# A change to a kernel

A Trainium2 kernel in raw Bass. Each change is traced through the code before it is run; then its result is given, and at the end why.

## The inputs

From the reference program:

~~~python
kernel_name = 'mk_recurrent_d1_jaxref_r8_c8ed87'
_drawn_inputs = setup_inputs
def setup_inputs(seed: int=0):
    np.random.seed(seed)
    _w = jnp.asarray
    def _L0_attn_setup():
        import jax, jax.numpy as jnp
        import numpy as np
        EMBED = 512
        H = 32
        KV = 8
        D = EMBED // H
        REP = H // KV
        def _rope(t, cos, sin):
            t = t.reshape(*t.shape[:-1], 2, D // 2)
            t1, t2 = (t[..., 0, :], t[..., 1, :])
            return jnp.concatenate([t1 * cos - t2 * sin, t1 * sin + t2 * cos], axis=-1)
        key = jax.random.key(seed)
        ks = jax.random.split(key, 7)
        B, S = (1, 256)
        x = jax.random.normal(ks[0], (B, S, EMBED), dtype=jnp.float32)
        wq = jax.random.normal(ks[1], (EMBED, EMBED), dtype=jnp.float32) * 0.02
        bq = jax.random.normal(ks[2], (EMBED,), dtype=jnp.float32) * 0.02
        wk = jax.random.normal(ks[3], (EMBED, KV * D), dtype=jnp.float32) * 0.02
        bk = jax.random.normal(ks[4], (KV * D,), dtype=jnp.float32) * 0.02
        wv = jax.random.normal(ks[5], (EMBED, KV * D), dtype=jnp.float32) * 0.02
        bv = jax.random.normal(ks[6], (KV * D,), dtype=jnp.float32) * 0.02
        return {'x': x, 'wq': wq, 'bq': bq, 'wk': wk, 'bk': bk, 'wv': wv, 'bv': bv}
    _L0_attn_in = _L0_attn_setup()
    def _L0_ffn_setup():
        import jax, jax.numpy as jnp
        import numpy as np
        C_CLAMP = 0.5
        EPS = 1e-06
        key = jax.random.key(seed)
        ks = jax.random.split(key, 6)
        B_, S, D, O, R, E = (4, 256, 512, 512, 16, 8)
        x = jax.random.normal(ks[0], (B_, S, D), dtype=jnp.float32)
        W = jax.random.normal(ks[1], (O, D), dtype=jnp.float32) * (1.0 / np.sqrt(D))
        b = jax.random.normal(ks[2], (O,), dtype=jnp.float32) * 0.01
        A = jax.random.normal(ks[3], (E, D, R), dtype=jnp.float32) * (1.0 / np.sqrt(D))
        Bm = jax.random.normal(ks[4], (E, R, O), dtype=jnp.float32) * (1.0 / np.sqrt(R))
        p_scores = jax.random.uniform(ks[5], (E,), dtype=jnp.float32)
        return {'x': x, 'W': W, 'b': b, 'A': A, 'B': Bm, 'p_scores': p_scores}
    _L0_ffn_in = _L0_ffn_setup()
    _d = {'L0_attn_x': _L0_attn_in['x'], 'L0_attn_wq': _L0_attn_in['wq'], 'L0_attn_bq': _L0_attn_in['bq'], 'L0_attn_wk': _L0_attn_in['wk'], 'L0_attn_bk': _L0_attn_in['bk'], 'L0_attn_wv': _L0_attn_in['wv'], 'L0_attn_bv': _L0_attn_in['bv'], 'L0_ffn_W': _L0_ffn_in['W'], 'L0_ffn_b': _L0_ffn_in['b'], 'L0_ffn_A': _L0_ffn_in['A'], 'L0_ffn_B': _L0_ffn_in['B'], 'L0_ffn_p_scores': _L0_ffn_in['p_scores']}
    _x0 = _d['L0_attn_x']
    _d['L0_attn_x'] = jax.random.normal(jax.random.fold_in(jax.random.key(seed), 1), (1, 1024, 512), dtype=_x0.dtype)
    del _x0
    return _d
def setup_inputs(seed=0):
    import zlib
    import numpy as np
    out = dict(_drawn_inputs(seed))
    spreads = {}
    factors = {'L0_attn_wq': 8.0,
     'L0_attn_bq': 8.0,
     'L0_attn_wk': 8.0,
     'L0_attn_bk': 8.0,
     'L0_attn_wv': 4.183,
     'L0_ffn_W': 2.852,
     'L0_ffn_b': 25.559,
     'L0_ffn_A': 5.79,
     'L0_ffn_B': 5.755,
     'L0_ffn_p_scores': 8.0,
     'L0_attn_bv': 4.493}
    for name, (base, spread) in spreads.items():
        noise = np.random.default_rng([zlib.crc32(name.encode()), seed]).standard_normal(out[name].shape)
        drawn = base * np.exp(spread * noise) if base else spread * noise
        out[name] = jnp.asarray(drawn.astype(out[name].dtype))
    for name, factor in factors.items():
        out[name] = (out[name] * factor).astype(out[name].dtype)
    return out
~~~

## The kernel

This version passes the check below. Parts that the changes do not touch are left out, as marked.

~~~python
from contextlib import ExitStack
import numpy as np
import concourse.bass as bass
from concourse import mybir
from concourse.alu_op_type import AluOpType as ALU
F32 = mybir.dt.float32
BF16 = mybir.dt.bfloat16
F32R = mybir.dt.float32r
ACT = mybir.ActivationFunctionType
AX = mybir.AxisListType
P = 128
S = 1024
E = 512
H, KV = 32, 8
D = E // H
REP = H // KV
NT = S // P
NE = E // P
HALF = S // 2
TH = NT // 2
CHUNKS = H // KV
RANK = 128
PARTS, PART_BUFS = 2, 3
Q_SLOTS = (0, 0, 1)
K_SLOTS = (0, 1, 0)
ROWS = 64
KR = D * len(Q_SLOTS)
KM = KR + 2
SLOT_DMAS = 2 * len(Q_SLOTS)
VC = 32
PB = 4
ROW_ORDER = [j // 2 + (D // 2) * (j % 2) for j in range(D)]
PARTNER = [i ^ 4 for i in range(32)]
C_CLAMP, EPS_LN, EPS_M = 0.5, 1e-5, 1e-6
PJ = ([("xT", t, "act") for t in range(4)]
      + [("k", 0, "dve"), ("xT", 4, "act"), ("xT", 5, "act"), ("q", (0, 0), "dve"), ("xT", 6, "act"), ("xT", 7, "act"),
         ("k", 1, "dve"), ("q", (0, 1), "dve"), ("v", 0, "dve"), ("v", 1, "dve")])
MIXED = [("q", (1, 0), 0), ("q", (1, 1), 3), ("u", 0, 4), ("q", (2, 0), 3), ("u", 1, 4), ("q", (2, 1), 3), ("z", 0, 3),
         ("q", (3, 0), 2), ("z", 1, 3), ("q", (3, 1), 2), ("z", 2, 3), ("z", 3, 2)]
for _kind, _i, _rows in MIXED:
    if _kind == "z":
        PJ += [("m", _i, "act")]
    PJ += [(_kind, _i, "act" if _kind == "u" else "dve")]
    if (_kind, _i) == ("z", 1):
        PJ += [("max0", 0, "act")]
PJ_AT = {(kind, i): n for n, (kind, i, _) in enumerate(PJ)}
def emptied(n):
    who = PJ[n][2]
    return who, sum(w == who for _, _, w in PJ[:n + 1])
ST_PER, SM_PER = 66, 34
MAX1_SLOT, MAX0_SLOT = 2, 10
OUT1_SLOT, OUT0_SLOT = 3, 11
LAG = 2
def st_score(g, s, h):
    return ST_PER * g + 4 * s + h + (s >= MAX1_SLOT) + (s >= MAX0_SLOT)
def st_max1(g):
    return ST_PER * g + 4 * MAX1_SLOT
def st_max0(g):
    return ST_PER * g + 4 * MAX0_SLOT + 1
def sm_base(g):
    return 31 + SM_PER * g
def sm_score(g, e, first=False):
    return sm_base(g) + e + (1 if e >= 2 * OUT1_SLOT else 0) + (1 if e >= 2 * OUT0_SLOT else 0) \
        + (1 if first and e < 2 * OUT1_SLOT else 0)
def sm_out1(g):
    return sm_base(g) + 2 * OUT1_SLOT
def sm_out0(g):
    return sm_base(g) + 2 * OUT0_SLOT + 1
LAST = KV - 1
SM_LAST = {what: sm_base(LAST) + i for i, what in enumerate((4, "out1", 5, 6, 7, "out0", "tail"))}
LATE_UNITS = {0: [(4, 0), (4, 1)], 1: [(4, 2), (4, 3), (4, NE)], 3: [(5, 0), (5, 1)], 4: [(5, 2), (5, 3)],
              5: [(5, NE), (6, 0)], 6: [(6, 1), (6, 2)], 7: [(6, 3), (6, NE)], 8: [(7, 0)],
              9: [(7, 1), (7, 2)], 10: [(7, 3), (7, NE)]}
def build(nc, x, wq, wk, wv, biases, bv, wT, b, A, B, p_sc, cosT, sinT, ident, identb, ones, out):
    ctx = ExitStack()
    with ctx:
        def sb(name, shape, dt=F32):
            return ctx.enter_context(nc.sbuf_tensor(name, shape, dt))
        def sem(name):
            return ctx.enter_context(nc.semaphore(name))
        x_sb = sb("x_sb", [P, NT, E])
        n_parts = PART_BUFS * PARTS * HALF
        arena = sb("arena", [P, n_parts + 2 * HALF * 2 + NE * E + 2 * S])
        probs = arena[:, 0:PB * REP * HALF].rearrange("p (b h n) -> p b h n", b=PB, h=REP)
        def piece(start, *shape):
            letters = "abcd"[:len(shape)]
            return arena[:, start:start + int(np.prod(shape))].rearrange(
                f"p ({' '.join(letters)}) -> p {' '.join(letters)}", **dict(zip(letters, shape)))
        wq_sb = piece(0, NE, E)
        tables = piece(NE * E, 2, S)
        rot = piece(NE * E + 2 * S, 2, HALF)
        swp = piece(NE * E + 2 * S + 2 * HALF, 2, HALF)
        parts_at = NE * E + 2 * S + 4 * HALF
        parts = arena[:, parts_at:parts_at + n_parts].rearrange(
            "p (b k n) -> p b k n", b=PART_BUFS, k=PARTS)
# ... lines 96 to 109 left out
        qA = sb("qA", [P, 2, KV // 2, REP, HALF], F32R)
        kA = sb("kA", [P, KV // 2, S], F32R)
# ... lines 112 to 119 left out
        vg = sb("vg", [P, 2, NT, VC])
# ... lines 121 to 134 left out
        maxT = sb("maxT", [32, 2, P], F32R)
        rsum = sb("rsum", [P, TH * REP])
        sm = ctx.enter_context(nc.psum_tensor("sm", [P, 2, S], F32))
        st = ctx.enter_context(nc.psum_tensor("st", [P, 3, HALF], F32))
        oT = ctx.enter_context(nc.psum_tensor("oT", [P, HALF], F32))
        def pj(n):
            return oT[:, :] if n % 4 == 3 else st[:, n % 4, :]
# ... lines 142 to 157 left out
        st_full, st_free = sem("st_full"), sem("st_free")
        max_hi, max_parts, max_in = sem("max_hi"), sem("max_parts"), sem("max_in")
        v_ready, pv_done = sem("v_ready"), sem("pv_done")
        heads_out, sums_inv, heads_scaled, heads_gated, group_done = (sem(n) for n in (
            "heads_out", "sums_inv", "heads_scaled", "heads_gated", "group_done"))
# ... lines 163 to 165 left out
        def dense(t):
            return z_sb[:, t, :] if t < TH else late_gate[:, t - TH, :]
        LATE = (KV - 1) * REP * D
        def load_tables(queue, odd):
            rows = slice(odd * ROWS, (odd + 1) * ROWS)
            queue.dma_start(bias[rows, 0:CHUNKS, :], biases[:, 0:CHUNKS, :]
                            .rearrange("(d a h) c k -> a d h c k", a=2, h=REP)[odd]).then_inc(small_in, 16)
            queue.dma_start(bias[rows, CHUNKS, :], biases[:, CHUNKS, :]
                            .rearrange("(d h a) k -> a d h k", a=2, h=REP)[odd]).then_inc(small_in, 16)
            for to, table in ((cos_sb, cosT), (sin_sb, sinT)):
                queue.dma_start(to[rows, :],
                                table.rearrange("(d a h) n -> a d h n", a=2, h=REP)[odd]).then_inc(tab_in, 16)
        block = ctx.enter_context(nc.Block())
        @block.sync
        def _(sp):
# ... lines 181 to 192 left out
            sp.dma_start(b_sb[:, :], b.partition_broadcast(P)).then_inc(ffn_in, 16)
            def maxima_row(g, half):
                base = ROWS * (g % 2)
                sp.dma_start(qA[base + KR:base + KM, half, g // 2, :, :].bitcast(F32)
                             .rearrange("p h (r c) -> p (h r) c", c=P),
                             maxT[:, half, :].bitcast(F32)).then_inc(max_in, 16)
            sp.wait_ge(ones_set, 1)
            for n, (kind, i) in enumerate(halves):
# ... lines 201 to 215 left out
            for g in range(KV):
                sp.wait_ge(st_free, st_max1(g) + 1)
                sp.wait_ge(max_in, 16 * (2 * g + 1))
                maxima_row(g, 1)
                if g < LAST:
                    sp.wait_ge(st_free, st_max0(g) + 1)
                    sp.wait_ge(max_in, 16 * (2 * g + 2))
                    maxima_row(g + 1, 0)
            o_t = out.rearrange("(t p) n -> p t n", p=P)
# ... lines 225 to 232 left out
            sp.wait_ge(group_done, KV + 1)
            sp.dma_start(o_t[:, TH:NT, LATE:E], x_sb[:, TH:NT, LATE:E]).then_inc(stored, 16)
            sp.wait_ge(stored, 16 * (TH + 3))
        @block.gpsimd
        def _(pool):
            for n, v in enumerate((-0.5, 0.5, -1.0, 0.0)):
                pool.memset(consts[:, n:n + 1], v).then_inc(const_set, 1)
            pool.memset(vg[:, :, :, D + 1:VC], 0.0).then_inc(const_set, 1)
            pool.memset(vg[:, :, :, D:D + 1], 2.0).then_inc(const_set, 1)
            pool.memset(kA[:, :, :].bitcast(F32), 1.0).then_inc(ones_set, 1)
            pool.wait_ge(const_set, 6)
            def put_columns(k):
                for odd in range(2):
                    pool.tensor_copy(wq_rows[:, k, odd], wq_came[:, k, odd]).then_inc(wq_put, 1)
            for t in range(NT):
                pool.wait_ge(mean_var, t + 1)
                pool.tensor_scalar(mv[:, t, 1:2], mv[:, t, 1:2], EPS_LN, None, ALU.add).then_inc(eps_added, 1)
                pool.wait_ge(eps_added, t + 1)
                pool.tensor_tensor(rstd[:, t:t + 1], mv[:, t, 1:2], consts[:, 0:1], ALU.pow).then_inc(rstd_done, 1)
# ... lines 252 to 257 left out
            def rope_sum(n):
                pool.wait_ge(sin_mul, n + 1)
                pool.tensor_tensor(rot[:, n % 2, :], rot[:, n % 2, :], swp[:, n % 2, :], ALU.add).then_inc(rotated, 1)
            def low_part(n):
                pool.wait_ge(part1, n + 1)
                pool.tensor_tensor(parts[:, n % PART_BUFS, 1, :].bitcast(F32R), rot[:, n % 2, :],
                                   parts[:, n % PART_BUFS, 0, :], ALU.subtract).then_inc(part2, 1)
# ... lines 265 to 269 left out
            def split(n):
                rope_sum(n)
                low_part(n)
            def gamma(t):
# ... lines 274 to 276 left out
                pool.wait_ge(pow_step, 4 * t + 1)
                pool.tensor_scalar(gam[:, t, 1:2], gam[:, t, 1:2], EPS_M, None, ALU.add).then_inc(pow_step, 1)
                pool.wait_ge(pow_step, 4 * t + 2)
                pool.tensor_tensor(gam[:, t, 1:2], gam[:, t, 1:2], consts[:, 2:3], ALU.pow).then_inc(pow_step, 1)
# ... lines 281 to 283 left out
                pool.tensor_scalar(gam[:, t, 0:1], gam[:, t, 0:1], C_CLAMP, 1.0, ALU.mult,
                                   ALU.min).then_inc(gamma_done, 1)
            def maxima(half, count, filled, emptied_by):
                pool.wait_ge(sm_free, filled)
                if emptied_by is not None:
                    pool.wait_ge(*emptied_by)
                pool.tensor_tensor(maxp[:, half, 0:16], negmax[:, half, :], consts[:, 3:4].broadcast_to((P, 16)),
                                   ALU.add).then_inc(max_hi, 1)
                pool.wait_ge(max_hi, count)
                pool.tensor_tensor(maxp[:, half, 16:32], negmax[:, half, :], maxp[:, half, 0:16],
                                   ALU.subtract).then_inc(max_parts, 1)
            def group_values(g):
                cols = slice(g * D, (g + 1) * D)
                if g >= 2:
                    pool.wait_ge(pv_done, 16 * (g - 1))
                pool.tensor_tensor(vg[:, g % 2, :, 0:D], v_sb[:, :, cols],
                                   bv_sb[:, cols].unsqueeze(1).broadcast_to((P, NT, D)), ALU.add).then_inc(v_ready, 1)
            maxima(0, 1, 16, None)
            gamma(0)
            split(len(halves) - 2)
            gamma(1)
            split(len(halves) - 1)
            pool.wait_ge(pj_dve, emptied(PJ_AT["v", 1])[1])
            pool.wait_ge(wv_in, 32)
            group_values(0)
            gamma(2)
            gamma(3)
            maxima(1, 2, 32, None)
            def finish(g, half, n, gate_at):
                pool.wait_ge(heads_scaled, 2 * g + half + 1)
                cols = bass.ds(g * (REP * D), REP * D)
                ts = slice(half * TH, (half + 1) * TH)
                pool.tensor_tensor(gated[:, :, :], scaled[:, :, :], gate_at[:, :, cols],
                                   ALU.mult).then_inc(heads_gated, 1)
                pool.wait_ge(heads_gated, n + 1)
                pool.tensor_tensor(x_sb[:, ts, cols], x_sb[:, ts, cols], gated[:, :, :],
                                   ALU.add).then_inc(group_done, 1)
            def step(g, first=False):
                if not first:
                    group_values(g)
                maxima(0, 2 * g + 3, sm_score(g, 15) + 1,
                       (pj_full, PJ_AT["max0", 0] + 1) if first else (st_full, st_max0(g - 1) + 1))
                if first:
                    pool.wait_ge(gate_done, TH)
                finish(g, 0, g, z_sb)
                maxima(1, 2 * g + 4, sm_score(g, 31) + 1, (st_full, st_max1(g) + 1))
# ... lines 330 to 332 left out
            def add_late(t):
                pool.wait_ge(gate_done, t + 1)
                held = late_heads[:, t - TH, 0:LATE]
                pool.tensor_tensor(held, held, late_gate[:, t - TH, 0:LATE], ALU.mult).then_inc(late_scaled, 1)
                pool.wait_ge(late_scaled, t - TH + 1)
                pool.tensor_tensor(x_sb[:, t, 0:LATE], x_sb[:, t, 0:LATE], held, ALU.add).then_inc(late_added, 1)
# ... lines 339 to 349 left out
        def _(act):
# ... lines 351 to 354 left out
            for t in range(NT):
                act.wait_ge(pj_full, PJ_AT["xT", t] + 1)
                act.activation(xT[:, t // TH, :, t % TH * P:(t % TH + 1) * P],
                               pj(PJ_AT["xT", t]).rearrange("p (c n) -> p c n", c=NE), ACT.Copy).then_inc(pj_act, 1)
            def cast(n):
                act.wait_ge(rotated, n + 1)
                if n >= PART_BUFS:
                    act.wait_ge(stacked[n - PART_BUFS], 16 * SLOT_DMAS)
                act.activation(parts[:, n % PART_BUFS, 0, :].bitcast(F32R), rot[:, n % 2, :],
                               ACT.Copy).then_inc(part1, 1)
            for n in range(len(halves) - 2):
                cast(n)
# ... lines 367 to 373 left out
            def gate_tanh_of(t):
                act.wait_ge(gate_in, t + 1)
                act.activation(m_sb[:, t % 3, :], dense(t), ACT.Tanh, scale=0.5).then_inc(gate_tanh, 1)
            def squares(t):
                n = PJ_AT["m", t]
                act.wait_ge(pj_full, n + 1)
                if t >= 3:
                    act.wait_ge(gate_done, t - 2)
                if t >= 1:
                    act.wait_ge(norm_done, 2 * t)
                act.activation(junk[:, 1, :], pj(n), ACT.Square,
                               accum_out=norms[:, t, 1:2]).then_inc(norm_done, 1)
                act.activation(m_sb[:, t % 3, :], pj(n), ACT.Copy).then_inc(pj_act, 1)
                act.wait_ge(pj_dve, emptied(PJ_AT["z", t])[1])
                act.activation(junk[:, 0, :], z_sb[:, t, :], ACT.Square,
                               accum_out=norms[:, t, 0:1]).then_inc(norm_done, 1)
            squares(0)
            gate_tanh_of(0)
            cast(len(halves) - 2)
            squares(1)
            act.wait_ge(pj_full, PJ_AT["max0", 0] + 1)
            act.activation(maxT[:, 0, :], pj(PJ_AT["max0", 0]).bitcast(BF16)[0:32, 0:P], ACT.Copy).then_inc(pj_act, 1)
            gate_tanh_of(1)
            cast(len(halves) - 1)
            squares(2)
            squares(3)
            def evacuate(g, half, n, free):
                act.wait_ge(pv_done, 16 * g + 8 * (half + 1))
                if free is not None:
                    act.wait_ge(sm_full, free)
                act.activation(heads[:, half, :], oT[:, :], ACT.Copy).then_inc(heads_out, 1)
            def step(g, first=False, last=False):
                for s in range(16):
                    if s == MAX1_SLOT:
                        act.wait_ge(st_full, st_max1(g) + 1)
                        if not first:
                            act.wait_ge(max_in, 16 * 2 * g)
                        act.activation(maxT[:, 1, :], st[:, st_max1(0) % 3, :].bitcast(BF16)[0:32, 0:P],
                                       ACT.Copy).then_inc(st_free, 1)
                    if s == MAX0_SLOT and last:
                        pass
                    elif s == MAX0_SLOT:
                        act.wait_ge(st_full, st_max0(g) + 1)
                        act.wait_ge(max_in, 16 * (2 * g + 1))
                        act.activation(maxT[:, 0, :], st[:, st_max0(0) % 3, :].bitcast(BF16)[0:32, 0:P],
                                       ACT.Copy).then_inc(st_free, 1)
                    for h in range(REP):
                        late = 1 if last and s >= MAX0_SLOT else 0
                        act.wait_ge(st_full, st_score(g, s, h) + 1 - late)
                        if h == 0 and not (first and s < PB):
                            act.wait_ge(pv_done, 16 * g + s - PB + 1)
                        if first and h == 0 and s in (1, 2):
                            act.wait_ge(part2, len(halves))
                        if first and h == 0 and s == 3:
                            act.wait_ge(stacked[len(halves) - 1], 16 * SLOT_DMAS)
                        act.activation(probs[:, s % PB, h, :], st[:, (st_score(0, s, h) - late) % 3, :], ACT.Exp,
                                       scale=float(D) ** -0.5).then_inc(st_free, 1)
                        if first and (s, h) in ((1, 3), (3, 3)):
                            gate_tanh_of({1: 2, 3: 3}[s])
                        if last and (s, h) in ((3, 3), (7, 3), (10, 3), (15, 3)):
                            gate_tanh_of({3: 4, 7: 5, 10: 6, 15: 7}[s])
                        if s == LAG - 1 and h == 1 and not first:
                            evacuate(g - 1, 1, 2 * g - 1, sm_base(g - 1) + 2 * OUT1_SLOT + 1)
                        if s == 8 + LAG - 1 and h == 1:
                            evacuate(g, 0, 2 * g, None if first else sm_out0(g - 1) + 1)
            step(0, first=True)
            with act.Fori(1, LAST) as g:
                step(g)
            step(LAST, last=True)
            evacuate(LAST, 1, 2 * LAST + 1, SM_LAST["out1"] + 1)
        @block.vector
        def _(dve):
            def normalise(t):
                dve.wait_ge(rstd_done, t + 1)
                if t >= 2:
                    dve.wait_ge(pj_full, PJ_AT["xT", t - 2] + 1)
                dve.tensor_scalar(xn[:, t % 2, :], x_sb[:, t, :], mv[:, t, 0:1], rstd[:, t:t + 1],
                                  ALU.subtract, ALU.mult).then_inc(xn_done, 1)
            dve.memset(zeros, 0.0).then_inc(zeros_set, 1)
            for t in range(NT):
                dve.wait_ge(x_in[t], 16)
                dve.bn_stats(stats[:, t, :], x_sb[:, t, :]).then_inc(stats_done, 1)
# ... lines 456 to 479 left out
            for hh in range(2):
                e = PJ_AT["v", hh]
                dve.wait_ge(pj_full, e + 1)
                dve.tensor_copy(v_sb[:, hh * TH:(hh + 1) * TH, :],
                                pj(e).rearrange("p (t n) -> p t n", t=TH)).then_inc(pj_dve, 1)
            def row_max(n_full, bank, half, r, parts_done):
                dve.wait_ge(sm_full, n_full)
                if parts_done is not None:
                    dve.wait_ge(max_parts, parts_done)
                dve.tensor_reduce(negmax[:, half, r:r + 1], sm[:, bank, :], AX.X, ALU.max,
                                  negate=True).then_inc(sm_free, 1)
            def gate_sum(t):
                dve.wait_ge(gamma_done, t + 1)
                if t < TH:
                    dve.wait_ge(pj_act, emptied(PJ_AT["m", t])[1])
                dve.scalar_tensor_tensor(dense(t), m_sb[:, t % 3, :], gam[:, t, 0:1], dense(t),
                                         ALU.mult, ALU.add).then_inc(gate_in, 1)
            def gate(t):
                dve.wait_ge(gate_tanh, t + 1)
                dve.scalar_tensor_tensor(dense(t), m_sb[:, t % 3, :], 1.0, dense(t),
                                         ALU.add, ALU.mult).then_inc(gate_done, 1)
# ... lines 501 to 518 left out
            def scale_heads(n_full, bank, n, to, done):
                turned = sm[:, bank, 0:HALF].rearrange("p (t h c) -> p t h c", t=TH, h=REP)
                dve.wait_ge(sm_full, n_full)
                if done is not None:
                    dve.wait_ge(group_done, done)
                dve.reciprocal(rsum[:, :].rearrange("p (t h) -> p t h", t=TH), turned[:, :, :, D]).then_inc(sums_inv, 1)
                dve.wait_ge(sums_inv, n + 1)
                dve.tensor_tensor(to.rearrange("p t (h d) -> p t h d", h=REP), turned[:, :, :, 0:D],
                                  rsum[:, :].rearrange("p (t h) -> p t h", t=TH).unsqueeze(3)
                                  .broadcast_to((P, TH, REP, D)), ALU.mult).then_inc(heads_scaled, 1)
                dve.wait_ge(heads_scaled, n + 1)
                dve.sem_inc(sm_free, 1)
            def hold_heads(g, n_full, bank):
                scale_heads(n_full, bank, 2 * g + 1, late_heads[:, :, bass.ds(g * (REP * D), REP * D)], None)
            def step(g, first=False):
                for e in range(32):
                    if e == 2 * OUT1_SLOT and not first:
                        hold_heads(g - 1, sm_out1(g) + 1, sm_out1(0) % 2)
                    if e == 2 * OUT0_SLOT:
                        scale_heads(sm_out0(g) + 1, sm_out0(0) % 2, 2 * g, scaled[:, :, :], None if first else g)
                    row_max(sm_score(g, e, first) + 1, sm_score(0, e, first) % 2, e // 16, e % 16,
                            2 * g + e // 16 + 1 if e % 16 == 0 else None)
                    if first and e in (0, 3):
                        gate_sum({0: 2, 3: 3}[e])
                    if first and e == 5:
                        gate(2)
                    if first and e == 9:
                        gate(3)
# ... lines 547 to 549 left out
            def late_dense(t):
                n = SM_LAST[t]
                unread = uT[:, 0:HALF]
                dve.wait_ge(sm_full, n + 1)
                dve.tensor_tensor(dense(t), sm[:, n % 2, 0:HALF], b_sb[:, :], ALU.add).then_inc(late_copied, 1)
                dve.wait_ge(gate_done, t - 2)
                dve.tensor_copy(m_sb[:, t % 3, :], sm[:, n % 2, HALF:S]).then_inc(late_copied, 1)
                dve.wait_ge(late_copied, 2 * (t - TH) + 2)
                dve.sem_inc(sm_free, 1)
# ... lines 559 to 582 left out
        def _(pe):
            def claim(n):
                if n >= 4:
                    who, count = emptied(n - 4)
                    pe.wait_ge(pj_act if who == "act" else pj_dve, count)
            def project(kind, i, weight, columns, moving, rows=0):
                n = PJ_AT[kind, i]
                claim(n)
                for c in range(NE):
                    mm = pe.matmul(pj(n), weight[:, c, columns], moving[:, c, :], start=(c == 0), stop=(c == NE - 1))
                    if c == NE - 1:
                        mm.then_inc(pj_full, 1)
                    if c % 2 == 1:
                        for _ in range(max(0, min(2, rows - (c - 1)))):
                            next_maximum()
            def turn_tokens(t):
                n = PJ_AT["xT", t]
                pe.wait_ge(xn_done, t + 1)
                claim(n)
                for c in range(NE):
                    mm = pe.transpose(pj(n)[:, c * P:(c + 1) * P], xn[:, t % 2, c * P:(c + 1) * P], id_sb[:, :])
                mm.then_inc(pj_full, 1)
            def keep_warm(count):
                for _ in range(count):
                    pe.matmul(sm[:, 0, 0:HALF], zeros[:, 0:P], zeros[:, :], start=True, stop=True)
# ... lines 608 to 610 left out
            for kind, i, _ in PJ[:PJ_AT["v", 0]]:
# ... lines 612 to 614 left out
                elif kind == "k":
# ... lines 616 to 618 left out
                    for pair in range(2):
                        pe.wait_ge(pj_act, TH * i + 2 * pair + 2)
                        tok = slice(pair * 2 * P, (pair + 1) * 2 * P)
                        for c in range(NE):
                            for odd in range(2):
                                mm = pe.matmul(pj(n)[odd * ROWS:(odd + 1) * ROWS, tok], wk_sb[:, c, odd::2],
                                               xT[:, i, c, tok], start=(c == 0), stop=(c == NE - 1))
                    mm.then_inc(pj_full, 1)
                else:
                    pe.wait_ge(wq_put, 2)
                    project("q", i, wq_sb, slice(0, P), xT[:, i[1]])
            pe.wait_ge(wv_in, 32)
            for hh in range(2):
                n = PJ_AT["v", hh]
                claim(n)
                for t in range(TH):
                    for c in range(NE):
                        mm = pe.matmul(pj(n)[:, t * P:(t + 1) * P], xT[:, hh, c, t * P:(t + 1) * P], wv_sb[:, c, :],
                                       start=(c == 0), stop=(c == NE - 1))
                mm.then_inc(pj_full, 1)
            pe.wait_ge(wq_put, 2 * CHUNKS)
            def score_rows(g, e, bank, freed, halves_of_keys=(0, 1)):
                half, h, qt = e // 16, (e % 16) // TH, e % TH
                rows = slice(ROWS * (g % 2), ROWS * (g % 2) + KR)
                for kh in halves_of_keys:
                    if kh == 0 and freed is not None:
                        pe.wait_ge(sm_free, freed)
                    mm = pe.matmul(sm[:, bank, kh * HALF:(kh + 1) * HALF],
                                   qA[rows, half, g // 2, h, qt * P:(qt + 1) * P],
                                   kA[rows, g // 2, kh * HALF:(kh + 1) * HALF], start=True, stop=True)
                    if kh == 1:
                        mm.then_inc(sm_full, 1)
            entries = iter(range(32))
            def next_maximum():
                e = next(entries)
                for n in {0: (0, 1, 2), 16: (3,)}.get(e, ()):
                    pe.wait_ge(stacked[n], 16 * SLOT_DMAS)
                score_rows(0, e, e % 2, e - 1 if e >= 2 else None)
            def turn_maxima(out_bank, half):
                return pe.transpose(out_bank.bitcast(BF16)[0:32, 0:P], maxp[:, half, :], idb_sb[:, :])
            for kind, i, rows in MIXED:
# ... lines 660 to 664 left out
                if kind == "u":
                    project("u", i, A_sb, slice(0, RANK), xT[:, i], rows)
                if kind == "z":
                    dense_tile = xT[:, i // TH, :, i % TH * P:(i % TH + 1) * P]
                    n = PJ_AT["m", i]
                    claim(n)
                    pe.wait_ge(pj_act, emptied(PJ_AT["u", i // TH])[1])
                    pe.matmul(pj(n), uT[:, i * P:(i + 1) * P], B_sb[:, :], start=True, stop=True).then_inc(pj_full, 1)
                    project("z", i, dense_tile, slice(0, P), wT_sb, rows)
                if (kind, i) == ("z", 1):
                    pe.wait_ge(small_in, 80)
                    n = PJ_AT["max0", 0]
                    claim(n)
                    pe.wait_ge(max_parts, 1)
                    turn_maxima(pj(n), 0).then_inc(pj_full, 1)
            pe.wait_ge(const_set, 6)
            def claim_bank(bank):
                claim(4 + max(n for n in range(len(PJ)) if n % 4 == bank))
            for n in range(4, len(halves) - 2):
                pe.wait_ge(stacked[n], 16 * SLOT_DMAS)
            def values(g, s, exps, free):
                kt = s % NT
                pe.wait_ge(st_free, exps)
                if kt == 0:
                    if free is None and s == 0:
                        claim_bank(3)
                    if free is not None:
                        pe.wait_ge(heads_out, free)
                    if s == 0:
                        pe.wait_ge(v_ready, g + 1)
                for h in range(REP):
                    mm = pe.matmul(oT[h * VC:(h + 1) * VC, :], vg[:, g % 2, kt, :], probs[:, s % PB, h, :],
                                   start=(kt == 0), stop=(kt == NT - 1))
                mm.then_inc(pv_done, 1)
            def turn_heads(half, bank, n_heads, freed):
                pe.wait_ge(heads_out, n_heads)
                pe.wait_ge(sm_free, freed)
                for t in range(TH):
                    mm = pe.transpose(sm[:, bank, t * P:(t + 1) * P], heads[:, half, t * P:(t + 1) * P], id_sb[:, :])
                mm.then_inc(sm_full, 1)
            def late_unit(t, c):
                n = SM_LAST[t]
                if c == 0:
                    pe.wait_ge(sm_free, n - 1)
                if c < NE:
                    pe.matmul(sm[:, n % 2, 0:HALF], xT[:, 1, c, (t - TH) * P:(t - TH + 1) * P], wT_sb[:, c, :],
                              start=(c == 0), stop=(c == NE - 1))
                else:
                    pe.matmul(sm[:, n % 2, HALF:S], uT[:, t * P:(t + 1) * P], B_sb[:, :],
                              start=True, stop=True).then_inc(sm_full, 1)
            def step(g, first=False, last=False):
                for s in range(16):
                    half, kt = s // NT, s % NT
                    rows = slice(ROWS * (g % 2), ROWS * (g % 2) + KM)
                    fewer = 1 if last and s >= MAX0_SLOT else 0
                    def score_cols(h):
                        n = st_score(g, s, h) - fewer
                        if first and s == 0 and h < 3:
                            claim_bank(h)
                        else:
                            pe.wait_ge(st_free, n - 2)
                        pe.matmul(st[:, (st_score(0, s, h) - fewer) % 3, :],
                                  kA[rows, g // 2, kt * P:(kt + 1) * P], qA[rows, half, g // 2, h, :],
                                  start=True, stop=True).then_inc(st_full, 1)
                    def next_rows(e, kh):
                        if not last:
                            n = sm_score(g, e, first)
                            score_rows(g + 1, e, sm_score(0, e, first) % 2, n - 1, (kh,))
                    if s == MAX1_SLOT:
                        pe.wait_ge(max_parts, 2 * g + 2)
                        pe.wait_ge(st_free, st_max1(g) - 2)
                        turn_maxima(st[:, st_max1(0) % 3, :], 1).then_inc(st_full, 1)
                    if s == MAX0_SLOT and not last:
                        pe.wait_ge(max_parts, 2 * g + 3)
                        pe.wait_ge(st_free, st_max0(g) - 2)
                        turn_maxima(st[:, st_max0(0) % 3, :], 0).then_inc(st_full, 1)
                    if s % NT == 0:
                        pe.wait_ge(max_in, 16 * (2 * g + half + 1))
                    if s == OUT1_SLOT and not first:
                        n = SM_LAST["out1"] if last else sm_out1(g)
                        turn_heads(1, (n if last else sm_out1(0)) % 2, 2 * g, n - 1)
                    if s == OUT0_SLOT:
                        n = SM_LAST["out0"] if last else sm_out0(g)
                        turn_heads(0, (n if last else sm_out0(0)) % 2, 2 * g + 1, n - 1)
                    score_cols(0)
                    next_rows(2 * s, 0)
                    score_cols(1)
                    next_rows(2 * s, 1)
                    if s >= LAG:
                        at = s - LAG
                        values(g, at, st_score(g, at, 3) + 1 - (1 if last and at >= MAX0_SLOT else 0),
                               None if first and at == 0 else 2 * g + at // NT)
                    elif not first:
                        at = s - LAG + 16
                        values(g - 1, at, st_score(g - 1, at, 3) + 1, None)
                    if last:
                        for unit in LATE_UNITS.get(s, ()):
                            late_unit(*unit)
                    score_cols(2)
                    next_rows(2 * s + 1, 0)
                    score_cols(3)
                    next_rows(2 * s + 1, 1)
            step(0, first=True)
            for n in range(len(halves) - 2, len(halves)):
                pe.wait_ge(stacked[n], 16 * SLOT_DMAS)
            for g in range(1, LAST):
                step(g)
            step(LAST, last=True)
            for at in range(16 - LAG, 16):
                values(LAST, at, st_score(LAST, at, 3), None)
            turn_heads(1, SM_LAST["tail"] % 2, 2 * LAST + 2, SM_LAST["tail"] - 1)
def kernel(L0_attn_x, L0_attn_wq, L0_attn_bq, L0_attn_wk, L0_attn_bk, L0_attn_wv, L0_attn_bv,
           L0_ffn_W, L0_ffn_b, L0_ffn_A, L0_ffn_B, L0_ffn_p_scores):
    import concourse.bacc as bacc
    from concourse.bass_utils import run_bass_kernel_spmd
    def rows(a):
        a = np.asarray(a)
        a = a.reshape(*a.shape[:-1], -1, KV, D)[..., ROW_ORDER]
        return np.moveaxis(a, -1, -2).reshape(*a.shape[:-3], -1)
    def columns(a):
        own = a.reshape(-1, D, KV)
        partner = own.reshape(-1, D // 2, 2, KV)[:, :, ::-1].reshape(own.shape)
        return np.stack([own, partner], -1).reshape(-1, P, 2)
    inv_freq = np.float32(1.0) / np.float32(10000.0) ** (np.arange(0, D, 2, dtype=np.float32) / np.float32(D))
    ang = np.arange(S, dtype=np.float32)[:, None] * inv_freq[None, :]
    sign = np.array([-1.0 if d < D // 2 else 1.0 for d in ROW_ORDER], np.float32)
    pair = [d % (D // 2) for d in ROW_ORDER]
    cosT = np.repeat(np.cos(ang).T[pair], KV, axis=0)
    sinT = np.repeat(np.sin(ang).T[pair] * sign[:, None], KV, axis=0)
    f = {
        "x": np.asarray(L0_attn_x).reshape(S, E),
        "wq": rows(L0_attn_wq),
        "wk": rows(L0_attn_wk),
        "wv": np.asarray(L0_attn_wv),
        "biases": np.concatenate([columns(rows(L0_attn_bq)), columns(rows(L0_attn_bk))]).transpose(1, 0, 2),
        "bv": np.asarray(L0_attn_bv),
        "wT": np.asarray(L0_ffn_W).T,
        "b": np.asarray(L0_ffn_b),
        "A": np.asarray(L0_ffn_A).transpose(1, 0, 2).reshape(E, RANK),
        "B": np.asarray(L0_ffn_B).reshape(RANK, E),
        "p_sc": np.repeat(np.asarray(L0_ffn_p_scores), RANK // len(L0_ffn_p_scores))[:, None],
        "cosT": cosT.astype(np.float32),
        "sinT": sinT.astype(np.float32),
        "ident": np.eye(P, dtype=np.float32),
        "ones": np.ones((KM - KR, KV, S), np.float32).astype(mybir.dt.np(BF16)),
        "identb": np.eye(P, dtype=np.float32).astype(mybir.dt.np(BF16)),
    }
    nc = bacc.Bacc("TRN2", target_bir_lowering=False, num_devices=1)
    arrays = {f"in_{k}": np.ascontiguousarray(v) for k, v in f.items()}
    args = {k: nc.dram_tensor(f"in_{k}", v.shape, mybir.dt.from_np(v.dtype), kind="ExternalInput").ap()
            for k, v in ((k, arrays[f"in_{k}"]) for k in f)}
    out = nc.dram_tensor("out", (S, E), F32, kind="ExternalOutput").ap()
    build(nc, out=out, **args)
    r = run_bass_kernel_spmd(nc, [arrays], core_ids=[0])
    return r.results[0]["out"].reshape(1, S, E)
~~~

## The check

Each version is built for the chip and then run in the instruction-level simulator with its race detector on. The run must end, and the outputs must be finite and agree with the reference within bounds. A version can fail by a data race, a semaphore race, a deadlock, NaN or inf, wrong values, a read of memory that it has not written, or a refusal by the build. The simulator fills memory that was never written with NaN and refuses most reads of bytes that still belong to an earlier tile. The race detector takes semaphore waits and drains, with what follows from them, as order. Queue order serves between TensorE's matmuls and transposes, except in the row-tile case below; on another engine it does not order a compute instruction's write after an earlier compute instruction's read, whatever the distance. It also counts as data races, when nothing orders them, two engines on one PSUM bank and 32-partition quadrant, reads included; two matmuls from different row tiles of one tiling mode into one bank and quadrant; and two Pool instructions in which different Q7 cores both read or both write the same 16 partitions, the cores being counted from each operand's start partition. A wait on an engine's compute instruction covers its earlier compute instructions. Most reads of SBUF or PSUM bytes last written under another tensor's name are refused, padding included.

## Change 1, to the kernel above

~~~diff
--- before.py
+++ after.py
@@ -48,15 +48,28 @@
     who = PJ[n][2]
     return who, sum(w == who for _, _, w in PJ[:n + 1])
 ST_PER, SM_PER = 66, 34
-MAX1_SLOT, MAX0_SLOT = 2, 10
+MAX1_AT, MAX0_AT = 9, 41
 OUT1_SLOT, OUT0_SLOT = 3, 11
-LAG = 2
+BURST, LAG = 3, 3
+BURSTS = -(-REP * NT // BURST)
+SPAN = 512
+BLOCKS = 2 + (NT - 2) * HALF // SPAN
 def st_score(g, s, h):
-    return ST_PER * g + 4 * s + h + (s >= MAX1_SLOT) + (s >= MAX0_SLOT)
+    i = 4 * s + h
+    return ST_PER * g + i + (i >= MAX1_AT) + (i >= MAX0_AT)
 def st_max1(g):
-    return ST_PER * g + 4 * MAX1_SLOT
+    return ST_PER * g + MAX1_AT
 def st_max0(g):
-    return ST_PER * g + 4 * MAX0_SLOT + 1
+    return ST_PER * g + MAX0_AT + 1
+def block_parts(b):
+    if b in (0, BLOCKS - 1):
+        return [(0 if b == 0 else NT - 1, 0, HALF)]
+    at, end = HALF + SPAN * (b - 1), HALF + SPAN * b
+    cut = min(end, (at // HALF + 1) * HALF)
+    return [(a // HALF, a % HALF, a % HALF + z - a) for a, z in ((at, cut), (cut, end)) if z > a]
+def blocks_through(g, s):
+    kt = s % NT
+    return 2 * BLOCKS * g + BLOCKS * (s // NT) + (BLOCKS if kt == NT - 1 else 1 - (-kt * HALF // SPAN))
 def sm_base(g):
     return 31 + SM_PER * g
 def sm_score(g, e, first=False):
@@ -68,9 +81,9 @@
     return sm_base(g) + 2 * OUT0_SLOT + 1
 LAST = KV - 1
 SM_LAST = {what: sm_base(LAST) + i for i, what in enumerate((4, "out1", 5, 6, 7, "out0", "tail"))}
-LATE_UNITS = {0: [(4, 0), (4, 1)], 1: [(4, 2), (4, 3), (4, NE)], 3: [(5, 0), (5, 1)], 4: [(5, 2), (5, 3)],
-              5: [(5, NE), (6, 0)], 6: [(6, 1), (6, 2)], 7: [(6, 3), (6, NE)], 8: [(7, 0)],
-              9: [(7, 1), (7, 2)], 10: [(7, 3), (7, NE)]}
+LATE_UNITS = {2: [(4, 0), (4, 1)], 5: [(4, 2), (4, 3)], 8: [(4, NE)], 11: [(5, 0)], 14: [(5, 1), (5, 2)],
+              17: [(5, 3), (5, NE)], 20: [(6, 0), (6, 1)], 23: [(6, 2), (6, 3)], 26: [(6, NE), (7, 0)],
+              29: [(7, 1), (7, 2)], 31: [(7, 3)], 34: [(7, NE)]}
 def build(nc, x, wq, wk, wv, biases, bv, wT, b, A, B, p_sc, cosT, sinT, ident, identb, ones, out):
     ctx = ExitStack()
     with ctx:
@@ -295,7 +308,7 @@
             def group_values(g):
                 cols = slice(g * D, (g + 1) * D)
                 if g >= 2:
-                    pool.wait_ge(pv_done, 16 * (g - 1))
+                    pool.wait_ge(pv_done, 2 * BLOCKS * (g - 1))
                 pool.tensor_tensor(vg[:, g % 2, :, 0:D], v_sb[:, :, cols],
                                    bv_sb[:, cols].unsqueeze(1).broadcast_to((P, NT, D)), ALU.add).then_inc(v_ready, 1)
             maxima(0, 1, 16, None)
@@ -398,30 +411,29 @@
             squares(2)
             squares(3)
             def evacuate(g, half, n, free):
-                act.wait_ge(pv_done, 16 * g + 8 * (half + 1))
+                act.wait_ge(pv_done, blocks_through(g, NT * half + NT - 1))
                 if free is not None:
                     act.wait_ge(sm_full, free)
                 act.activation(heads[:, half, :], oT[:, :], ACT.Copy).then_inc(heads_out, 1)
             def step(g, first=False, last=False):
                 for s in range(16):
-                    if s == MAX1_SLOT:
-                        act.wait_ge(st_full, st_max1(g) + 1)
-                        if not first:
-                            act.wait_ge(max_in, 16 * 2 * g)
-                        act.activation(maxT[:, 1, :], st[:, st_max1(0) % 3, :].bitcast(BF16)[0:32, 0:P],
-                                       ACT.Copy).then_inc(st_free, 1)
-                    if s == MAX0_SLOT and last:
-                        pass
-                    elif s == MAX0_SLOT:
-                        act.wait_ge(st_full, st_max0(g) + 1)
-                        act.wait_ge(max_in, 16 * (2 * g + 1))
-                        act.activation(maxT[:, 0, :], st[:, st_max0(0) % 3, :].bitcast(BF16)[0:32, 0:P],
-                                       ACT.Copy).then_inc(st_free, 1)
                     for h in range(REP):
-                        late = 1 if last and s >= MAX0_SLOT else 0
+                        if 4 * s + h == MAX1_AT:
+                            act.wait_ge(st_full, st_max1(g) + 1)
+                            if not first:
+                                act.wait_ge(max_in, 16 * 2 * g)
+                            act.activation(maxT[:, 1, :], st[:, st_max1(0) % 3, :].bitcast(BF16)[0:32, 0:P],
+                                           ACT.Copy).then_inc(st_free, 1)
+                        if 4 * s + h == MAX0_AT and not last:
+                            act.wait_ge(st_full, st_max0(g) + 1)
+                            act.wait_ge(max_in, 16 * (2 * g + 1))
+                            act.activation(maxT[:, 0, :], st[:, st_max0(0) % 3, :].bitcast(BF16)[0:32, 0:P],
+                                           ACT.Copy).then_inc(st_free, 1)
+                        late = 1 if last and 4 * s + h >= MAX0_AT else 0
                         act.wait_ge(st_full, st_score(g, s, h) + 1 - late)
                         if h == 0 and not (first and s < PB):
-                            act.wait_ge(pv_done, 16 * g + s - PB + 1)
+                            act.wait_ge(pv_done, blocks_through(g, s - PB) if s >= PB
+                                        else blocks_through(g - 1, s - PB + 16))
                         if first and h == 0 and s in (1, 2):
                             act.wait_ge(part2, len(halves))
                         if first and h == 0 and s == 3:
@@ -432,9 +444,9 @@
                             gate_tanh_of({1: 2, 3: 3}[s])
                         if last and (s, h) in ((3, 3), (7, 3), (10, 3), (15, 3)):
                             gate_tanh_of({3: 4, 7: 5, 10: 6, 15: 7}[s])
-                        if s == LAG - 1 and h == 1 and not first:
+                        if (s, h) == (1, 1) and not first:
                             evacuate(g - 1, 1, 2 * g - 1, sm_base(g - 1) + 2 * OUT1_SLOT + 1)
-                        if s == 8 + LAG - 1 and h == 1:
+                        if (s, h) == (9, 1):
                             evacuate(g, 0, 2 * g, None if first else sm_out0(g - 1) + 1)
             step(0, first=True)
             with act.Fori(1, LAST) as g:
@@ -682,19 +694,23 @@
                 claim(4 + max(n for n in range(len(PJ)) if n % 4 == bank))
             for n in range(4, len(halves) - 2):
                 pe.wait_ge(stacked[n], 16 * SLOT_DMAS)
-            def values(g, s, exps, free):
-                kt = s % NT
-                pe.wait_ge(st_free, exps)
-                if kt == 0:
-                    if free is None and s == 0:
+            def values(g, half, b):
+                s = NT * half + block_parts(b)[-1][0]
+                fewer = 1 if g == LAST and 4 * s + 3 >= MAX0_AT else 0
+                pe.wait_ge(st_free, st_score(g, s, 3) + 1 - fewer)
+                if b == 0:
+                    if (g, half) == (0, 0):
                         claim_bank(3)
-                    if free is not None:
-                        pe.wait_ge(heads_out, free)
-                    if s == 0:
+                    else:
+                        pe.wait_ge(heads_out, 2 * g + half)
+                    if half == 0:
                         pe.wait_ge(v_ready, g + 1)
-                for h in range(REP):
-                    mm = pe.matmul(oT[h * VC:(h + 1) * VC, :], vg[:, g % 2, kt, :], probs[:, s % PB, h, :],
-                                   start=(kt == 0), stop=(kt == NT - 1))
+                for kt, first_col, end_col in block_parts(b):
+                    cols = slice(first_col, end_col)
+                    for h in range(REP):
+                        mm = pe.matmul(oT[h * VC:(h + 1) * VC, cols], vg[:, g % 2, kt, :],
+                                       probs[:, (NT * half + kt) % PB, h, cols],
+                                       start=(kt == 0), stop=(kt == NT - 1))
                 mm.then_inc(pv_done, 1)
             def turn_heads(half, bank, n_heads, freed):
                 pe.wait_ge(heads_out, n_heads)
@@ -712,66 +728,59 @@
                 else:
                     pe.matmul(sm[:, n % 2, HALF:S], uT[:, t * P:(t + 1) * P], B_sb[:, :],
                               start=True, stop=True).then_inc(sm_full, 1)
-            def step(g, first=False, last=False):
-                for s in range(16):
-                    half, kt = s // NT, s % NT
-                    rows = slice(ROWS * (g % 2), ROWS * (g % 2) + KM)
-                    fewer = 1 if last and s >= MAX0_SLOT else 0
-                    def score_cols(h):
-                        n = st_score(g, s, h) - fewer
-                        if first and s == 0 and h < 3:
-                            claim_bank(h)
-                        else:
-                            pe.wait_ge(st_free, n - 2)
-                        pe.matmul(st[:, (st_score(0, s, h) - fewer) % 3, :],
-                                  kA[rows, g // 2, kt * P:(kt + 1) * P], qA[rows, half, g // 2, h, :],
-                                  start=True, stop=True).then_inc(st_full, 1)
-                    def next_rows(e, kh):
-                        if not last:
-                            n = sm_score(g, e, first)
-                            score_rows(g + 1, e, sm_score(0, e, first) % 2, n - 1, (kh,))
-                    if s == MAX1_SLOT:
+            def group(g, first=False, last=False):
+                rows = slice(ROWS * (g % 2), ROWS * (g % 2) + KM)
+                for i in range(64):
+                    s, h = i // REP, i % REP
+                    half, kt, burst = s // NT, s % NT, i % (REP * NT) // BURST
+                    if i == MAX1_AT:
                         pe.wait_ge(max_parts, 2 * g + 2)
                         pe.wait_ge(st_free, st_max1(g) - 2)
                         turn_maxima(st[:, st_max1(0) % 3, :], 1).then_inc(st_full, 1)
-                    if s == MAX0_SLOT and not last:
+                    if i == MAX0_AT and not last:
                         pe.wait_ge(max_parts, 2 * g + 3)
                         pe.wait_ge(st_free, st_max0(g) - 2)
                         turn_maxima(st[:, st_max0(0) % 3, :], 0).then_inc(st_full, 1)
-                    if s % NT == 0:
+                    if i % (REP * NT) == 0:
                         pe.wait_ge(max_in, 16 * (2 * g + half + 1))
-                    if s == OUT1_SLOT and not first:
+                    fewer = 1 if last and i >= MAX0_AT else 0
+                    n = st_score(g, s, h) - fewer
+                    if first and i < 3:
+                        claim_bank(i)
+                    else:
+                        pe.wait_ge(st_free, n - 2)
+                    pe.matmul(st[:, n % 3, :], kA[rows, g // 2, kt * P:(kt + 1) * P], qA[rows, half, g // 2, h, :],
+                              start=True, stop=True).then_inc(st_full, 1)
+                    if not last:
+                        e = 2 * s + h // 2
+                        n = sm_score(g, e, first)
+                        score_rows(g + 1, e, n % 2, n - 1, (h % 2,))
+                    if i % BURST != BURST - 1 and i % (REP * NT) != REP * NT - 1:
+                        continue
+                    if i == 4 * OUT1_SLOT - 1 and not first:
                         n = SM_LAST["out1"] if last else sm_out1(g)
-                        turn_heads(1, (n if last else sm_out1(0)) % 2, 2 * g, n - 1)
-                    if s == OUT0_SLOT:
+                        turn_heads(1, n % 2, 2 * g, n - 1)
+                    if i == 4 * OUT0_SLOT - 1:
                         n = SM_LAST["out0"] if last else sm_out0(g)
-                        turn_heads(0, (n if last else sm_out0(0)) % 2, 2 * g + 1, n - 1)
-                    score_cols(0)
-                    next_rows(2 * s, 0)
-                    score_cols(1)
-                    next_rows(2 * s, 1)
-                    if s >= LAG:
-                        at = s - LAG
-                        values(g, at, st_score(g, at, 3) + 1 - (1 if last and at >= MAX0_SLOT else 0),
-                               None if first and at == 0 else 2 * g + at // NT)
-                    elif not first:
-                        at = s - LAG + 16
-                        values(g - 1, at, st_score(g - 1, at, 3) + 1, None)
+                        turn_heads(0, n % 2, 2 * g + 1, n - 1)
+                    b = (burst - LAG) % BURSTS
+                    if burst >= LAG:
+                        values(g, half, b)
+                    elif b < BLOCKS and half == 1:
+                        values(g, 0, b)
+                    elif b < BLOCKS and not first:
+                        values(g - 1, 1, b)
                     if last:
-                        for unit in LATE_UNITS.get(s, ()):
+                        for unit in LATE_UNITS.get(i, ()):
                             late_unit(*unit)
-                    score_cols(2)
-                    next_rows(2 * s + 1, 0)
-                    score_cols(3)
-                    next_rows(2 * s + 1, 1)
-            step(0, first=True)
+            group(0, first=True)
             for n in range(len(halves) - 2, len(halves)):
                 pe.wait_ge(stacked[n], 16 * SLOT_DMAS)
             for g in range(1, LAST):
-                step(g)
-            step(LAST, last=True)
-            for at in range(16 - LAG, 16):
-                values(LAST, at, st_score(LAST, at, 3), None)
+                group(g)
+            group(LAST, last=True)
+            for b in range(BURSTS - LAG, BLOCKS):
+                values(LAST, 1, b)
             turn_heads(1, SM_LAST["tail"] % 2, 2 * LAST + 2, SM_LAST["tail"] - 1)
 def kernel(L0_attn_x, L0_attn_wq, L0_attn_bq, L0_attn_wk, L0_attn_bk, L0_attn_wv, L0_attn_bv,
            L0_ffn_W, L0_ffn_b, L0_ffn_A, L0_ffn_B, L0_ffn_p_scores):
~~~

### Trace

1. Hunks in order.
 - Constants: maxima slots become entry indices `MAX1_AT, MAX0_AT = 9, 41`. `BURST, LAG = 3, 3`, `BURSTS`, `SPAN`, `BLOCKS` and the functions `block_parts`, `blocks_through` are new. `st_score`, `st_max1`, `st_max0` change the numbering of `st_full`/`st_free` and the three `st` banks.
 - `LATE_UNITS` is re-keyed by entry index 0..63 (`sm`, last group).
 - Pool `group_values`: the `pv_done` threshold changes (guards `vg`).
 - ACT: `evacuate` threshold, the maxima copies move inside the `h` loop, the `probs` reuse wait uses `blocks_through`, evacuation points are written as `(1, 1)` and `(9, 1)`.
 - PE `values`: takes `(g, half, b)`; waits on `st_free`, `heads_out`, `v_ready`; writes `oT`; increments `pv_done`.
 - PE `step` becomes `group`: a flat loop over 64 entries, with `turn_heads`, `values` and `late_unit` run only at burst ends. The tail loop changes.

2. Block arithmetic. `BLOCKS = 2 + 6*512//512 = 8`. `block_parts(0) = [(0,0,512)]`, and `block_parts(7) = [(7,0,512)]`. For b=1, at=512, end=1024, cut=min(1024,1024)=1024, giving (1,0,512) and an empty second part that is filtered. So one block is one key tile. `blocks_through(g, s)` gives 16g + 8(s//8) + 1 + kt: kt=3 yields 4 and kt=7 yields 8. Thus `2 * BLOCKS * (g - 1)` equals the old 16(g-1), and `evacuate` waits for 16g+8(half+1) as before. These expressions stay linear in `g`, which is a register in `act.Fori`.

3. Numbering of `st`. Entry 8 is number 8, max1 is 9, entry 9 is 10; entry 40 is 41, max0 is 42, entry 41 is 43; entry 63 is 65, and 66 numbers per group match `ST_PER`. ACT places each maximum before the exp of entries 9 and 41, and PE transposes before the same entries. Both maxima use bank 0 (9%3, 42%3). In the last group, entry 41 and later drop by one on both engines (`late`, `fewer`), and in `values` `4 * s + 3 >= MAX0_AT` first holds at s=10, whose h=3 entry is 43. Numbers agree.

4. Reuse of `probs`, with four slots. Exp of s=4 waits for `blocks_through(g, 0)`; s=0 in a later group waits for `blocks_through(g-1, 12)`. Each is the former reader of slot s%4. Does the PE ever need such an exp before it issues the block? Block 0 of half 0 is meant for the end of entry 11, while the exp of entry 16 is the first to wait on it. In half 0 this closes.

5. Burst ends, half 0. The gate is `if i % BURST != BURST - 1 and i % (REP * NT) != REP * NT - 1: continue`. For i in 0..31 the body runs at i=2,5,8,11,...,29 and 31, with `burst = i % 32 // 3` of 0..10. `b = (burst - 3) % 11`: bursts 0–2 give 8, 9, 10, which are not below `BLOCKS`, so nothing runs; bursts 3–10 give blocks 0–7. Block b needs the exp of entry 4b+3, and the burst ends at 3b+11 (31 for b=7). b=0: 3 against 11. b=4: 19 against 23. b=7: 31 against 31, already issued. All waits can be met in half 0.

6. Burst ends, half 1. Is the gate aligned with `burst`? The gate takes `i % 3`, whereas `burst` takes `(i % 32) // 3`, and 32 is not a multiple of 3. For i≥32 the body runs at i = 32, 35, 38, 41, 44, 47, 50, 53, 56, 59, 62, and at 63 by the second term. The offsets i-32 are 0, 3, 6, ..., 30, 31, so bursts are 0..10 and then 10 again. Each body now runs at the first entry of its burst rather than the last.

7. Consequence for `turn_heads(0, ...)`. It runs at `if i == 4 * OUT0_SLOT - 1`, which is i=43. 43%3=1 and 43%32=11, so the `continue` is taken and the transpose is never issued. Is that itself a block? In group 0, `sm_out0(0)` is 54 and e=22 has number 55. PE at entry 44 waits for `sm_free` 54, satisfied by numbers 0..53, and the second key half at entry 45 raises `sm_full` to 55. DVE, at `e == 2 * OUT0_SLOT`, waits for `sm_out0(g) + 1` = 55, so it passes on the wrong increment and reads bank 0, which still holds e=20's scores. It then frees, and later maxima run one number behind. That yields wrong finite numbers, and PE is not yet stopped. The write of e=23 into bank 0 waits for `sm_free` 55, which the DVE gives after `heads_scaled`, so no race follows there.

8. Values in half 1 of group 0. i=41, b=0: needs the exp of entry 35, issued; `heads_out` ≥ 1 comes from ACT at (9,1), entry 37, also issued. i=47, b=2: needs 43. i=53, b=4: needs 51. i=56, b=5: needs 55. i=59, b=6: needs 59, just issued. i=62, b=7: `s = 8 + 7 = 15`, and `pe.wait_ge(st_free, st_score(g, s, 3) + 1 - fewer)` asks for 65+1 = 66, i.e. the exp of entry 63.

9. Can 66 arrive? At i=62 PE has issued `st` numbers 0..64 only, since entry 63's score matmul is in the next trip of the same PE program. ACT's exp of entry 63 waits for `st_full` ≥ 66, so at most 65 increments of `st_free` exist. PE waits on ACT and ACT waits on a matmul behind PE's own wait. The only `st_free` increments printed are ACT's maxima copies and exps, and ACT's stream is in order. This is independent of timing.

10. Does anything stop PE earlier? Max0 at i=41 waits for `max_parts` 3, which Pool gives after `sm_free` 48 (e=15, issued at entries 30 and 31), ahead of DVE's misread at e=22. Entry 32's `max_in` 32 follows from max1 at entry 9. Exp of s=15 waits for block 3 of half 1, issued at i=50. So group 0 does reach i=62.

11. Remaining places. The `LATE_UNITS` key 34 also falls through `continue` (34%3=1), so unit (7, NE) would be lost. i=63 would repeat block 7 and add a ninth `pv_done` for the half. The final loop `range(8, 8)` is empty. Both mismatches lie beyond the stop. The unprinted parts (gamma, late_dense, rope) are not needed.

12. Ranking. The missing head transpose gives wrong numbers only if the run ends, and it cannot end: the wait at entry 62 of the first group is unsatisfiable on every schedule. The forecast is a deadlock between PE and ACT in group 0.

Verdict before the run: it deadlocks (chance of passing: 2 in 100).

### Result

The version deadlocked.

~~~text
DeadlockException: Deadlock detected!
simulate(): machine quiescent with 43 timeline(s) still parked — deadlock:
  core 0 I-1579: parked on SemWait { wait: SyncWait { sync_type: semaphore, id: 150, ant_name: Some("sm_full"), wait_mode: sem_ge_imm, wait_value: Some(64), wait_reg: None }, receive_overhead_ns: 7 }
  core 0 I-173: parked on SemWait { wait: SyncWait { sync_type: semaphore, id: 153, ant_name: Some("st_free"), wait_mode: sem_ge_imm, wait_value: Some(76), wait_reg: None }, receive_overhead_ns: 0 }
  core 0 I-2480: parked on SemWait { wait: SyncWait { sync_type: semaphore, id: 153, ant_name: Some("st_free"), wait_mode: sem_ge_imm, wait_value: Some(66), wait_reg: None }, receive_overhead_ns: 29 }
[cut]
~~~

## Trying a fix

Steps 6 and 9 found it: `st_free` 66 at I-2480 is PE's wait for block 7 at entry 62. `sm_full` 64, DVE's wait for e=30, lacks step 7's transpose. SP's 76 is `st_max1(1) + 1`. The message is cut. The gate must count within the half, like `burst`.

~~~diff
--- before.py
+++ after.py
@@ -756,5 +756,5 @@
                         n = sm_score(g, e, first)
                         score_rows(g + 1, e, n % 2, n - 1, (h % 2,))
-                    if i % BURST != BURST - 1 and i % (REP * NT) != REP * NT - 1:
+                    if i % (REP * NT) % BURST != BURST - 1 and i % (REP * NT) != REP * NT - 1:
                         continue
                     if i == 4 * OUT1_SLOT - 1 and not first:
~~~

Half 1 now runs its bodies at 34, 37, 40, 43 and so on to 61, then 63. Block 7 follows entry 63's score matmul, entry 43 issues the head transpose, key 34 issues unit (7, NE), and each half has eight blocks. Later groups and the last group's `sm` order run for the first time; their printed counts agree, but the left-out `late_dense` callers remain a risk. Chance of passing: 88 in 100.

The patched version passed the check.

The pass confirms that every wait through the last group can now be met, so the unseen `late_dense` callers did no harm; the version was not run on a chip. The patch cures the fault, adds no wait and gives up nothing of the change. No other printed place needs mending.

## Why change 1 failed

The deciding rule comes from the code: one in-order PE program may not wait on a result of its own later matmul. The Trainium skill's page on debugging hangs lists unsatisfiable semaphore waits as a cause, so a chip would hang too. The kernel before the change was protected by `at = s - LAG`: in the slot loop the values always belonged to a slot two back, whose score matmuls had already been issued.

The trace in hindsight. Steps 8 and 9 decided it. Step 6 is false in one phrase, "Each body now runs at the first entry of its burst": i=63 has offset 31, the last entry of burst 10.

The failing run got past entries 41 and 44, as steps 7 and 10 argued. DVE parked at e=30 had already passed the misread at e=22 that step 7 predicts, but the run stopped before its outputs could be compared.

The second faults of steps 7 and 11 are absent from the patched version: 43 % 32 % 3 and 34 % 32 % 3 are both 2, so the head transpose and late unit (7, NE) are issued. Offset 30 no longer fires, so block 7 is not repeated. Its pass tests these repairs together, not one by one.

Steps 9 and 10 assume that the left-out lines add no `st_free` increment and start the first `max_in`; PE parked at entry 62 bears both out.

To carry over. When nested slots become a flat loop cut into bursts, check that the gate and the burst number use the same origin in every half. Then compare each wait at a burst end with the highest matmul number already issued.
